# A change to a kernel

A Trainium2 kernel in raw Bass. Each change is traced through the code before it is run; then its result is given, and at the end why.

## The inputs

From the reference program:

~~~python
kernel_name = 'mk_hybrid_d1_jaxref_r8_07a818'
~~~

The reference program's inputs, by name, type and shape:

~~~text
L0_attn_a_hidden_states: float32 [4, 512, 128]
L0_attn_a_W_in: float32 [512, 128]
L0_attn_a_conv_w: float32 [256, 1, 4]
L0_attn_a_conv_b: float32 [256]
L0_attn_a_W_x: float32 [40, 256]
L0_attn_a_W_dt: float32 [256, 8]
L0_attn_a_b_dt: float32 [256]
L0_attn_a_W_out: float32 [128, 256]
L0_attn_a_A_log: float32 [256, 16]
L0_attn_a_D: float32 [256]
L0_attn_b_Wq: float32 [128, 1024]
L0_attn_b_Wkv: float32 [128, 2048]
L0_attn_b_pre_proj: float32 [16, 16]
L0_attn_b_mem_k: float32 [16, 16, 64]
L0_attn_b_mem_v: float32 [16, 16, 64]
L0_attn_b_Wout: float32 [1024, 128]
L0_attn_b_bout: float32 [128]
L0_ffn_Wqkv: float32 [6, 128, 3072]
L0_ffn_q_scale: float32 [6, 64]
L0_ffn_k_scale: float32 [6, 64]
L0_ffn_Wo: float32 [6, 1024, 128]
L0_ffn_ln_g: float32 [6, 128]
L0_ffn_ln_b: float32 [6, 128]
L0_ffn_W1: float32 [6, 128, 682]
L0_ffn_b1: float32 [6, 682]
L0_ffn_W2: float32 [6, 341, 128]
L0_ffn_b2: float32 [6, 128]
~~~

## The kernel

This version passes the check below. Parts that the changes do not touch are left out, as marked.

~~~python
from contextlib import ExitStack
import concourse.bass as bass
import numpy as np
from concourse import mybir
ALU = mybir.AluOpType
ACT = mybir.ActivationFunctionType
AX_X = mybir.AxisListType.X
F32 = mybir.dt.float32
BF16 = mybir.dt.bfloat16
U32 = mybir.dt.uint32
ds = bass.ds
P = 128
B, N, D = 4, 512, 128
H, DH = 16, 64
INNER = H * DH
WIN = 32
DEPTH = LAYERS = 6
HID = 341
PAD = WIN + 1
ROW = PAD + N
TILES = N // P
LT = B * TILES
PAIRS = H // 2
WPT = P // WIN
# ... lines 25 to 35 left out
HCH = [(0, 128), (128, 128), (256, 85)]
def rotary_tables():
    half = np.arange(0, DH, 2, dtype=np.float32)
# ... lines 39 to 44 left out
    scale = base[None, :] ** power[:, None]
    scale = np.concatenate([scale, scale], -1).astype(np.float32)
# ... lines 47 to 97 left out
def ln_scalar(act, k, s, dst, base):
    for b in range(B + 1):
# ... lines 100 to 104 left out
        if b >= 1:
# ... lines 106 to 108 left out
            act.activation(k.ln_std[:, (b - 1) % 2, :], k.psum[:, 2 + (b - 1) % 2, 0:P], ACT.Sqrt,
                           bias=k.eps[:, 0:1]).then_inc(s["ln_sd"], 1)
def ln_vector(dve, k, s, src, dst, base, gain=None, shift=None):
    for stage in range(LN_STAGES):
# ... lines 113 to 117 left out
        if 0 <= b < B:
            std = k.ln_std[:, b % 2, :]
# ... lines 120 to 128 left out
def norm_phase(k, phase):
# ... lines 130 to 132 left out
    with ExitStack() as ctx:
        s = names(ctx, phase, nc, *LN_SEMS)
        k.ln_sq = ctx.enter_context(nc.sbuf_tensor(f"{phase}_ln_sq", [P, 2, N], F32))
        k.ln_std = ctx.enter_context(nc.sbuf_tensor(f"{phase}_ln_std", [P, 2, P], F32))
# ... lines 137 to 146 left out
def load_phase(k, a):
# ... lines 148 to 150 left out
    with ExitStack() as ctx:
# ... lines 152 to 167 left out
        def _(pool):
# ... lines 169 to 181 left out
            band = k.mask_f[:, 0:2 * WIN]
            pool.wait_ge(s["built"], 1 + 7)
            pool.memset(band, 0.0).then_inc(s["built"], 1)
            for w in range(WPT):
                rows = slice(WIN * w, WIN * (w + 1))
                part = k.mask_f[rows, 0:2 * WIN]
# ... lines 188 to 262 left out
STACK = LAYERS * LT
V_DMAS = 10 * 16
EXP_LN = "natural_log_exp_and_others"
def ffn_stack(k, a, phase):
    nc = k.nc
# ... lines 268 to 274 stand in the diff
                  "ff_in", "ff_mean", "ff_centred", "ff_squared", "ff_var", "ff_x", "ff_logged", "ff_y", "ff_polish", "ff_rstd", "ff_wide", "ff_scaled",
                  "ff_gained", "gate_full", "gate_evac", "val_full", "val_evac", "out_full", "out_evac", "scrap")
        def sb(name, shape, dt=F32):
            return ctx.enter_context(nc.sbuf_tensor(f"{phase}_{name}", shape, dt))
        wqkv = sb("wqkv", [P, 3 * INNER])
        wo = sb("wo", [P, PAIRS, D])
        w1 = sb("w1", [P, 2 * HID])
        w2 = sb("w2", [P, 3, D])
        rot = sb("rot", [P, 4, TILES, DH])
# ... lines 284 to 290 stand in the diff
        qT = sb("qT", [P, PAIRS, P])
        kT = sb("kT", [P, PAIRS, 2, WIN + 2 * P])
        v_tok = sb("v_tok", [P, 2, 2, PAIRS, DH])
        v2 = sb("v2", [P, 2, WPT, 2, PAIRS, DH])
        prob = sb("prob", [P, H, 2 * WIN])
        probT = sb("probT", [P, PAIRS, P])
        top = sb("top", [P, H])
        den = sb("den", [P, H])
        rden = sb("rden", [P, H])
        o_tok = sb("o_tok", [P, H, DH])
        oT = sb("oT", [P, PAIRS, P])
        wo_sb = sb("wo_sb", [P, P])
        xn = sb("xn", [P, N])
        ffsq = sb("ffsq", [P, N])
        ffn = sb("ffn", [P, 5, P])
        std = sb("std", [P, P])
        gate = sb("gate", [P, 2, N])
        hid = sb("hid", [P, 3, N])
        psum = k.psum
        qk_bank = psum[:, 0:2, :].rearrange("p a n -> p (a n)").rearrange("p (h e) -> p h e", e=DH)
        sc_bank = psum[:, 4:6, :].rearrange("p a n -> p (a n)").rearrange("p (h w) -> p h w", w=2 * WIN)
        T0, T1, F0, F1 = 2, 3, 6, 7
        def v_sem(slot):
            return s["v_in_even"] if slot == 0 else s["v_in_odd"]
        def v_count(t, j):
            return V_DMAS * (t // 2 + 1 if isinstance(t, int) else (t - j % 2) // 2 + 1)
        def on(g, lag):
            return not isinstance(g, int) or 0 <= g - lag < STACK
        def through(g, lag):
            return min(g - lag, STACK - 1) + 1 if isinstance(g, int) else g - lag + 1
        def wait(eng, sem, count):
            if not isinstance(count, int) or count > 0:
                eng.wait_ge(s[sem], 1 + count)
        def wait_apart(eng, sem, count):
            if not isinstance(count, int) or count > 0:
# ... lines 326 to 337 stand in the diff
                def spread_v(t, slot):
                    v_in = v_sem(slot)
                    wait_apart(sp, "v0_evac", t + 1)
                    wait_apart(sp, "v1_evac", t + 1)
                    wait_apart(sp, "pv_done", t - 1)
                    for par in range(2):
                        r0 = DH * par
                        sp.dma_start(v2[r0:r0 + WIN, slot, 0, par, :, :], v_tok[P - WIN:P, 1 - slot, par, :, :]).then_inc(v_in, 16)
                        sp.dma_start(v2[r0 + WIN:r0 + 2 * WIN, slot, 0, par, :, :], v_tok[0:WIN, slot, par, :, :]).then_inc(v_in, 16)
                        for w in range(1, WPT):
                            sp.dma_start(v2[r0:r0 + 2 * WIN, slot, w, par, :, :], v_tok[WIN * (w - 1):WIN * (w + 1), slot, par, :, :]).then_inc(v_in, 16)
# ... lines 349 to 358 stand in the diff
                        spread_v(LT * L + t, t % 2)
                        if t == 2:
                            wait_apart(sp, "wo_full", LT * L)
                            sp.dma_start(wo[:, :, :], row(a["Wo"], 0, D).rearrange("l (c p) d -> p (l c) d", p=P)).then_inc(s["wo_in"], 16)
                        if t == 6:
# ... lines 364 to 374 left out
                for sem in ("wk_in", "wv_in", "wq_in", "wo_in", "w1_in"):
# ... lines 376 to 380 left out
            def _(pe):
                def turn(bank, src, heads0, sem):
                    for c in range(4):
                        h = heads0 + 2 * c
                        last = pe.transpose(psum[:, bank, c * P:(c + 1) * P], src[:, h:h + 2, :].rearrange("p h e -> p (h e)"), k.ident[:, :])
                    last.then_inc(s[sem], 1)
                def step(L, b, j, g, ff):
                    f = None if ff is None else B * ff[0] + ff[1]
                    first = b == 0 and j == 0
                    def project(which, sem):
                        for n in range(2):
                            last = pe.matmul(psum[:, n, :], xs[:, j % 2, :], wqkv[:, INNER * which + 512 * n:INNER * which + 512 * (n + 1)], start=True, stop=True)
                        last.then_inc(s[sem], 1)
                    def free_v1():
                        wait(pe, "v1_evac", through(g, 1))
                        if f is not None:
                            wait(pe, *(("out_evac", f), ("ff_x", f + 1), ("ff_scaled", f + 1), ("val_evac", 3 * f + 3))[j])
                    def gated(c):
                        h0, m = HCH[c]
# ... lines 400 to 404 left out
                            wait(pe, "ff_gained", f + 1)
                        wait(pe, "gate_evac", n)
                        pe.matmul(psum[0:m, F0, :], w1[:, HID + h0:HID + h0 + m], xn[:, :], start=True, stop=True).then_inc(s["gate_full"], 1)
                        if c == 0:
                            wait(pe, "v1_evac", through(g, 0))
# ... lines 410 to 492 stand in the diff
                                pe.wait_ge(s["wo_in"], 1 + 16 * (L + 1))
                            wait(pe, "v0_evac", through(g, 0))
                            wait(pe, "wo_evac", through(g, 4))
                            if f is not None and j == 2:
                                wait(pe, "gate_evac", 3 * f + 3)
                            for n in range(2):
                                wait(pe, f"ot{n}_evac", through(g, 3))
# ... lines 500 to 539 stand in the diff
                groups(pe, group)
            @block.scalar
            def _(act):
                def copy(out, src):
                    return act.activation(out, src, ACT.Copy)
# ... lines 545 to 592 stand in the diff
                        sj = (j - 1) % 4
                        slot = WIN + P * (sj % 2)
                        if on(g, 2):
                            wait(act, "scores", through(g, 2))
                        for n in range(2):
                            wait(act, f"kt{n}_full", through(g, 1))
                            turned = psum[:, T0 + n, :].rearrange("p (c t) -> p c t", c=4)
                            for par in range(2):
                                rows = slice(DH * par, DH * (par + 1))
                                if sj == 1:
                                    copy(kT[rows, 4 * n:4 * n + 4, par, 0:WIN], turned[rows, :, P - WIN:P])
                                last = copy(kT[rows, 4 * n:4 * n + 4, par, slot:slot + P], turned[rows, :, :])
# ... lines 605 to 652 stand in the diff
            @block.vector
            def _(dve):
                dve.memset(kT[:, :, :, :], 0.0).then_inc(s["zeroed"], 1)
                dve.memset(v2[:, :, :, :, :, :], 0.0).then_inc(s["zeroed"], 1)
                dve.memset(v_tok[:, :, :, :, :], 0.0).then_inc(s["zeroed"], 1)
# ... lines 658 to 668 left out
                def rotate(g, j, half, name):
                    dve.wait_ge(s[f"{name}_sq"], 1 + g + 1)
                    for n in range(2):
                        wait(dve, f"{name}t{n}_full", through(g, 2))
                    cos = rot[:, half, j, :].unsqueeze(1).to_broadcast([P, H, DH])
                    dve.tensor_tensor(rope[:, j % 2, half, :, :], qk_bank, cos, ALU.mult)
                    wait(dve, f"{name}_added", through(g, 1))
# ... lines 676 to 682 stand in the diff
                    def hidden(c):
                        h0, m = HCH[c]
                        n = 3 * f + c
                        if c == 0:
                            wait(dve, "out_full", f)
                        dve.wait_ge(s["gate_evac"], 1 + n + 1)
                        dve.wait_ge(s["val_full"], 1 + n + 1)
                        dve.scalar_tensor_tensor(hid[0:m, c, :], psum[0:m, F1, :], layer_col(k.b1, ff[0], m, 0, c), gate[0:m, c % 2, :],
                                                 ALU.add, ALU.mult).then_inc(s["val_evac"], 1)
                    if on(g, 2):
                        wait(dve, "exp_done", through(g, 2))
                        dve.tensor_reduce(den[:, :], prob[:, :, :], AX_X, ALU.add).then_inc(s["summed"], 1)
                        wait(dve, "summed", through(g, 2))
                        dve.reciprocal(rden[:, :], den[:, :]).then_inc(s["rden_done"], 1)
# ... lines 697 to 709 stand in the diff
                    if f is not None and j == 1:
                        dve.wait_ge(s["ff_wide"], 1 + f + 1)
                        dve.tensor_tensor(xn[:, :], xn[:, :], psum[:, F1, :], ALU.mult).then_inc(s["ff_scaled"], 1)
# ... lines 713 to 726 stand in the diff
                        wait(dve, "top", through(g, 1))
                        for n in range(2):
                            wait(dve, f"pt{n}_full", through(g, 2))
                        dve.tensor_tensor(prob[:, :, :], sc_bank, top[:, :].unsqueeze(2).to_broadcast([P, H, 2 * WIN]), ALU.subtract).then_inc(s["sub_done"], 1)
                def group(L, b, g, ff):
                    for j in range(4):
                        step(L, b, j, g + j, ff)
                groups(dve, group)
            @block.gpsimd
            def _(pool):
                def polished(dst, x, y, z, h, sem, base, done):
                    pool.tensor_tensor(z, y, y, ALU.mult).then_inc(s[sem], 1)
                    wait(pool, sem, base + 1)
                    pool.tensor_tensor(h, z, x, ALU.mult).then_inc(s[sem], 1)
                    wait_apart(pool, sem, base + 2)
                    pool.tensor_scalar(z, h, -0.5, 1.5, ALU.mult, ALU.add).then_inc(s[sem], 1)
                    wait(pool, sem, base + 3)
                    pool.tensor_tensor(dst, y, z, ALU.mult).then_inc(s[done], 1)
                def step(L, b, j, g, ff):
                    f = None if ff is None else B * ff[0] + ff[1]
                    def add(half, name):
# ... lines 748 to 764 stand in the diff
                        wait(pool, "wo_evac", through(g, 3))
# ... lines 766 to 779 stand in the diff
                groups(pool, group)
def layer_vec(x, L):
    return x[:, L:L + 1] if isinstance(L, int) else x[:, ds(L, 1)]
def layer_col(x, L, m, which, c):
# ... lines 784 to 787 left out
def mamba_phase(k, a):
    nc = k.nc
    psum = k.psum
    with ExitStack() as ctx:
# ... lines 792 to 795 left out
        def sb(name, shape, dt=F32):
            return ctx.enter_context(nc.sbuf_tensor(f"mb_{name}", shape, dt))
# ... lines 798 to 940 left out
        with nc.Block() as block:
            @block.tensor
            def _(pe):
                with pe.Fori(0, B) as b:
                    def sums(n):
                        for c in range(CI):
# ... lines 947 to 949 left out
                            pe.matmul(psum[:, 4 + c, :], k.ident[:, :], hc[:, (CI * n + c) % 4, :], start=(n == 0), stop=(n == DS - 1),
                                      skip_group_check=True).then_inc(s["y_full"], 1)
# ... lines 952 to 1046 left out
KEYS = MEM + N
def topk_phase(k, a):
    nc = k.nc
    psum = k.psum
    with ExitStack() as ctx:
        s = names(ctx, "tk", nc, "w_in", "mem_turned", "mem_copied", "scaled", "staged", "proj_full", "proj_evac", "qs_done", "dots", "copied", "added", "m8", "removed",
                  "neg_top", "e_done", "p_done", "pt_full", "pt_evac", "pv_full", "rden", "o_done", "ot_full", "ot_evac", "y_full", "y_done", "scrap")
        def sb(name, shape, dt=F32):
            return ctx.enter_context(nc.sbuf_tensor(f"tk_{name}", shape, dt))
# ... lines 1056 to 1064 left out
        qT = sb("qT", [P, PAIRS, N])
        kT = sb("kT", [P, PAIRS, N])
# ... lines 1067 to 1069 left out
        scores = sb("scores", [P, 2, 2, KEYS])
# ... lines 1071 to 1075 left out
        rden = sb("rden", [P, 2, 1])
        o_tok = sb("o_tok", [P, H, DH])
# ... lines 1078 to 1114 left out
        QK_UNITS, V_UNITS = 4, 2
        TILE_UNITS = QK_UNITS + V_UNITS
# ... lines 1117 to 1122 left out
        def flat(x):
            return x.rearrange("p o e -> p (o e)")
# ... lines 1125 to 1188 left out
                def output(b, pos):
                    pe.wait_ge(s["o_done"], 1 + unit(b, pos + 1, 0, 0))
                    for half in range(2):
                        for c in range(4):
                            hh = 8 * half + 2 * c
                            last = pe.transpose(psum[:, 4 + half, P * c:P * (c + 1)], o_tok[:, hh:hh + 2, :].rearrange("p h e -> p (h e)"), k.ident[:, :])
                        last.then_inc(s["ot_full"], 1)
                    pe.wait_ge(s["ot_evac"], 1 + 2 * (TILES * b + pos) + 2)
                    for c in range(PAIRS):
                        last = pe.matmul(psum[:, 2, H * MEM:H * MEM + P], wout[:, c, :], oT[:, c, :], start=(c == 0), stop=(c == PAIRS - 1))
                    last.then_inc(s["y_full"], 1)
# ... lines 1200 to 1394 left out
        def sb(name, shape, dt=F32):
            return ctx.enter_context(nc.sbuf_tensor(name, shape, dt))
        k = Kit()
        k.nc = nc
        k.psum = ctx.enter_context(nc.psum_tensor("psum", [P, 8, 512], F32))
        k.X, k.XB = (sb(name, [P, B, ROW]) for name in ("X", "XB"))
        k.XA = sb("XA", [P, B + 1, ROW])
        k.ident, k.ident_bf, k.mean_w = sb("ident", [P, P]), sb("ident_bf", [P, P], BF16), sb("mean_w", [P, P])
        k.row_w = sb("row_w", [P, TILES, P])
        k.mask_f, k.causal, k.band = sb("mask_f", [P, P]), sb("causal", [P, P], BF16), sb("band", [P, 2, 8, 2 * WIN], BF16)
        k.eps, k.one, k.magic = sb("eps", [P, 1]), sb("one", [P, 1]), sb("magic", [P, 2 * H], U32)
# ... lines 1406 to 1440 left out
~~~

## The check

Each version is built for the chip and then run in the instruction-level simulator with its race detector on. The run must end, and the outputs must be finite and agree with the reference within bounds. A version can fail by a data race, a semaphore race, a deadlock, NaN or inf, wrong values, a read of memory that it has not written, or a refusal by the build. The simulator fills memory that was never written with NaN and refuses most reads of bytes that still belong to an earlier tile.

## Change 1, to the kernel above

~~~diff
--- before.py
+++ after.py
@@ -268,7 +268,7 @@
     with ExitStack() as ctx:
         s = names(ctx, phase, nc, "wk_in", "wv_in", "wq_in", "wo_in", "w1_in", "w2_in", "tabled", "zeroed",
                   "xs_ready", "k_full", "q_full", "v0_full", "v1_full", "k_sq", "q_sq", "v0_evac", "v1_evac", "v_in_even", "v_in_odd",
-                  "k_rot", "q_rot", "k_ss", "q_ss", "k_added", "q_added", "x_ready", "logged", "y_ready", "polish", "rn_ready", "k_normed", "q_normed",
+                  "k_rot", "q_rot", "k_ss", "q_ss", "k_added", "q_added", "k_clamped", "k_logged", "k_inverse", "k_polish", "k_rn", "k_normed", "q_clamped", "q_logged", "q_inverse", "q_polish", "q_rn", "q_normed",
                   "pt0_full", "pt1_full", "pt0_evac", "pt1_evac", "kt0_full", "kt1_full", "kt0_evac", "kt1_evac",
                   "qt0_full", "qt1_full", "qt0_evac", "qt1_evac", "ot0_full", "ot1_full", "ot0_evac", "ot1_evac",
                   "scores", "top", "sub_done", "exp_done", "summed", "rden_done", "pv_done", "on_done", "wo_full", "wo_evac", "res_done",
@@ -284,7 +284,7 @@
         xs = sb("xs", [P, 2, P])
         sq = sb("sq", [P, 2, H, DH])
         ss = sb("ss", [P, 2 * H])
-        nt = sb("nt", [P, 5, 2 * H])
+        nt = sb("nt", [P, 2, 5, H])
         rn = sb("rn", [P, 2 * H])
         rope = sb("rope", [P, 2, 2, H, DH])
         t2 = sb("t2", [P, 2, H, DH])
@@ -326,12 +326,16 @@
                 wait_alone(eng, s[sem], count, s["scrap"])
         def groups(eng, group):
             for b in range(B):
-                group(0, b, 4 * b, (0, b - 2) if b >= 2 else None)
+                group(0, b, 4 * b, feed_forward(0, b))
             with eng.Fori(1, LAYERS) as L:
                 for b in range(B):
-                    group(L, b, LT * L + 4 * b, (L, b - 2) if b >= 2 else (L - 1, b + 2))
+                    group(L, b, LT * L + 4 * b, feed_forward(L, b))
             for b in range(2):
-                group(LAYERS, b, STACK + 4 * b, (LAYERS - 1, b + 2))
+                group(LAYERS, b, STACK + 4 * b, feed_forward(LAYERS, b))
+        def feed_forward(L, b):
+            if b >= 2:
+                return None if isinstance(L, int) and L == LAYERS else (L, b - 2)
+            return None if isinstance(L, int) and L == 0 else (L - 1, b + 2)
         with nc.Block() as block:
             @block.sync
             def _(sp):
@@ -349,10 +353,10 @@
                 def layer(L):
                     row = lambda x, c0, c1: x[L:L + 1, :, c0:c1] if isinstance(L, int) else x[ds(L, 1), :, c0:c1]
                     flat = lambda x: x.rearrange("l p n -> p (l n)")
+                    wait_apart(sp, "v1_full", LT * L)
+                    sp.dma_start(wqkv[:, 2 * INNER:3 * INNER], flat(row(a["Wqkv"], 2 * INNER, 3 * INNER))).then_inc(s["wv_in"], 16)
                     wait_apart(sp, "k_full", LT * L)
                     sp.dma_start(wqkv[:, INNER:2 * INNER], flat(row(a["Wqkv"], INNER, 2 * INNER))).then_inc(s["wk_in"], 16)
-                    wait_apart(sp, "v1_full", LT * L)
-                    sp.dma_start(wqkv[:, 2 * INNER:3 * INNER], flat(row(a["Wqkv"], 2 * INNER, 3 * INNER))).then_inc(s["wv_in"], 16)
                     wait_apart(sp, "q_full", LT * L)
                     sp.dma_start(wqkv[:, 0:INNER], flat(row(a["Wqkv"], 0, INNER))).then_inc(s["wq_in"], 16)
                     for t in range(LT):
@@ -410,83 +414,91 @@
                             wait(pe, "ff_scaled", f + 1)
                         wait(pe, "val_evac", n)
                         pe.matmul(psum[0:m, F1, :], w1[:, h0:h0 + m], xn[:, :], start=True, stop=True).then_inc(s["val_full"], 1)
-                    if on(g, 0):
-                        if first:
-                            pe.wait_ge(s["wk_in"], 1 + 16 * (L + 1))
-                        wait(pe, "q_rot", through(g, 1))
-                        pe.wait_ge(s["xs_ready"], 1 + g + 1)
-                        project(1, "k_full")
-                    if on(g, 2):
-                        for n in range(2):
-                            if n == 0:
-                                wait(pe, "exp_done", through(g, 2))
-                            if on(g, 3):
-                                wait(pe, f"ot{n}_evac", through(g, 3))
-                            else:
-                                wait(pe, f"qt{n}_evac", through(g, 2))
-                            turn(T0 + n, prob, 8 * n, f"pt{n}_full")
-                    if on(g, 0):
-                        if first:
-                            pe.wait_ge(s["wv_in"], 1 + 16 * (L + 1))
-                        for par in range(2):
-                            if par == 0:
-                                wait(pe, "wo_evac", through(g, 4))
-                                wait(pe, "v0_evac", through(g, 1))
-                            else:
-                                free_v1()
-                            heads = wqkv[:, 2 * INNER:].rearrange("p (c r e) -> p r c e", r=2, e=DH)[:, par, :, :]
-                            pe.matmul(psum[:, F0 + par, :], xs[:, j % 2, :], heads, start=True, stop=True).then_inc(s[f"v{par}_full"], 1)
-                    if on(g, 1):
-                        wait(pe, "k_normed", through(g, 1))
-                        for n in range(2):
-                            if on(g, 2):
+                    def feed(piece):
+                        if f is None:
+                            return
+                        if piece == "mean":
+                            wait(pe, "v1_evac", through(g, 0))
+                            wait(pe, "out_evac", f)
+                            wait(pe, "ff_in", f + 1)
+                            pe.matmul(psum[:, F1, :], k.mean_w[:, :], xn[:, :], start=True, stop=True).then_inc(s["ff_mean"], 1)
+                        if piece == "var":
+                            wait(pe, "ff_squared", f + 1)
+                            for n in range(TILES):
+                                last = pe.matmul(psum[WIN * n:WIN * (n + 1), F1, 0:P], k.mean_w[:, 0:WIN], ffsq[:, P * n:P * (n + 1)], start=True, stop=True)
+                            last.then_inc(s["ff_var"], 1)
+                        if piece == "wide":
+                            wait(pe, "v1_evac", through(g, 0))
+                            wait(pe, "ff_x", f + 1)
+                            wait(pe, "ff_rstd", f + 1)
+                            for n in range(TILES):
+                                last = pe.matmul(psum[:, F1, P * n:P * (n + 1)], k.row_w[:, n, :], std[:, :], start=True, stop=True)
+                            last.then_inc(s["ff_wide"], 1)
+                        if piece == "out":
+                            pe.wait_ge(s["w2_in"], 1 + 16 * 3 * (ff[0] + 1))
+                            wait(pe, "v1_evac", through(g, 0))
+                            wait(pe, "val_evac", 3 * f + 3)
+                            for c, (h0, m) in enumerate(HCH):
+                                last = pe.matmul(psum[:, F1, :], w2[0:m, c, :], hid[0:m, c, :], start=(c == 0), stop=(c == 2))
+                            last.then_inc(s["out_full"], 1)
+                    def keys():
+                        if on(g, 0):
+                            if first:
+                                pe.wait_ge(s["wk_in"], 1 + 16 * (L + 1))
+                            wait(pe, "q_rot", through(g, 1))
+                            project(1, "k_full")
+                    def values():
+                        if on(g, 0):
+                            if first:
+                                pe.wait_ge(s["wv_in"], 1 + 16 * (L + 1))
+                            pe.wait_ge(s["xs_ready"], 1 + g + 1)
+                            for par in range(2):
+                                if par == 0:
+                                    wait(pe, "wo_evac", through(g, 4))
+                                    wait(pe, "v0_evac", through(g, 1))
+                                else:
+                                    free_v1()
+                                heads = wqkv[:, 2 * INNER:].rearrange("p (c r e) -> p r c e", r=2, e=DH)[:, par, :, :]
+                                pe.matmul(psum[:, F0 + par, :], xs[:, j % 2, :], heads, start=True, stop=True).then_inc(s[f"v{par}_full"], 1)
+                    def queries():
+                        if on(g, 0):
+                            if first:
+                                pe.wait_ge(s["wq_in"], 1 + 16 * (L + 1))
+                            wait(pe, "k_rot", g + 1)
+                            project(0, "q_full")
+                    def turn_prob():
+                        if on(g, 2):
+                            wait(pe, "exp_done", through(g, 2))
+                            for n in range(2):
+                                if on(g, 3):
+                                    wait(pe, f"ot{n}_evac", through(g, 3))
+                                else:
+                                    wait(pe, f"qt{n}_evac", through(g, 2))
+                                turn(T0 + n, prob, 8 * n, f"pt{n}_full")
+                    def turn_keys():
+                        if on(g, 1):
+                            wait(pe, "k_normed", through(g, 1))
+                            for n in range(2):
+                                if on(g, 2):
+                                    wait(pe, f"pt{n}_evac", through(g, 2))
+                                turn(T0 + n, rope[:, (j - 1) % 2, 1, :, :], 8 * n, f"kt{n}_full")
+                    def turn_queries():
+                        if on(g, 1):
+                            wait(pe, "q_normed", through(g, 1))
+                            for n in range(2):
+                                wait(pe, f"kt{n}_evac", through(g, 1))
+                                turn(T0 + n, rope[:, (j - 1) % 2, 0, :, :], 8 * n, f"qt{n}_full")
+                    def weigh():
+                        if on(g, 2):
+                            for n in range(2):
                                 wait(pe, f"pt{n}_evac", through(g, 2))
-                            turn(T0 + n, rope[:, (j - 1) % 2, 1, :, :], 8 * n, f"kt{n}_full")
-                    if f is not None and j == 2:
-                        gated(0)
-                    if on(g, 2):
-                        for n in range(2):
-                            wait(pe, f"pt{n}_evac", through(g, 2))
-                        wait(pe, "sub_done", through(g, 2))
-                        pe.wait_ge(v_sem(j % 2), 1 + v_count(g - 2, j))
-                        for c in range(PAIRS):
-                            for w in range(WPT):
-                                last = pe.matmul(psum[WIN * w:WIN * (w + 1), 4 + c // 4, (c % 4) * P:(c % 4 + 1) * P],
-                                                 probT[:, c, WIN * w:WIN * (w + 1)], v2[:, j % 2, w, :, c, :], start=True, stop=True)
-                        last.then_inc(s["pv_done"], 1)
-                    if f is not None and j == 0:
-                        wait(pe, "v1_evac", through(g, 0))
-                        wait(pe, "out_evac", f)
-                        wait(pe, "ff_in", f + 1)
-                        pe.matmul(psum[:, F1, :], k.mean_w[:, :], xn[:, :], start=True, stop=True).then_inc(s["ff_mean"], 1)
-                    if f is not None and j == 1:
-                        wait(pe, "v1_evac", through(g, 0))
-                        wait(pe, "ff_x", f + 1)
-                        wait(pe, "ff_rstd", f + 1)
-                        for n in range(TILES):
-                            last = pe.matmul(psum[:, F1, P * n:P * (n + 1)], k.row_w[:, n, :], std[:, :], start=True, stop=True)
-                        last.then_inc(s["ff_wide"], 1)
-                    if f is not None and j == 2:
-                        gated(1)
-                    if f is not None and j == 3:
-                        pe.wait_ge(s["w2_in"], 1 + 16 * 3 * (ff[0] + 1))
-                        wait(pe, "v1_evac", through(g, 0))
-                        wait(pe, "val_evac", 3 * f + 3)
-                        for c, (h0, m) in enumerate(HCH):
-                            last = pe.matmul(psum[:, F1, :], w2[0:m, c, :], hid[0:m, c, :], start=(c == 0), stop=(c == 2))
-                        last.then_inc(s["out_full"], 1)
-                    if on(g, 0):
-                        if first:
-                            pe.wait_ge(s["wq_in"], 1 + 16 * (L + 1))
-                        pe.wait_ge(s["k_rot"], 1 + g + 1)
-                        project(0, "q_full")
-                    if on(g, 1):
-                        wait(pe, "q_normed", through(g, 1))
-                        for n in range(2):
-                            wait(pe, f"kt{n}_evac", through(g, 1))
-                            turn(T0 + n, rope[:, (j - 1) % 2, 0, :, :], 8 * n, f"qt{n}_full")
-                    if f is not None and j == 2:
-                        gated(2)
+                            wait(pe, "sub_done", through(g, 2))
+                            pe.wait_ge(v_sem(j % 2), 1 + v_count(g - 2, j))
+                            for c in range(PAIRS):
+                                for w in range(WPT):
+                                    last = pe.matmul(psum[WIN * w:WIN * (w + 1), 4 + c // 4, (c % 4) * P:(c % 4 + 1) * P],
+                                                     probT[:, c, WIN * w:WIN * (w + 1)], v2[:, j % 2, w, :, c, :], start=True, stop=True)
+                            last.then_inc(s["pv_done"], 1)
                     def output():
                         if on(g, 3):
                             if b == 0 and j == 3:
@@ -500,40 +512,56 @@
                             for c in range(PAIRS):
                                 last = pe.matmul(psum[:, F0, 0:P], wo[:, c, :], oT[:, c, :], start=(c == 0), stop=(c == PAIRS - 1))
                             last.then_inc(s["wo_full"], 1)
-                    if j != 2:
-                        output()
-                    if on(g, 1):
-                        for n in range(2):
-                            wait(pe, f"kt{n}_evac", through(g, 1))
-                            wait(pe, f"qt{n}_evac", through(g, 1))
+                    def score():
+                        if on(g, 1):
+                            for n in range(2):
+                                wait(pe, f"kt{n}_evac", through(g, 1))
+                                wait(pe, f"qt{n}_evac", through(g, 1))
+                            if on(g, 2):
+                                wait(pe, "on_done", through(g, 2))
+                            sj = (j - 1) % 4
+                            for half in range(2):
+                                pe.matmul(psum[:, 4 + half, :], k.ident_bf[:, :], k.band[:, int(sj == 0), :, :].rearrange("p h w -> p (h w)"),
+                                          start=True, stop=False, skip_group_check=True)
+                            for c in range(PAIRS):
+                                for w in range(WPT):
+                                    t0 = P * (sj % 2) + WIN * w
+                                    last = pe.matmul(psum[WIN * w:WIN * (w + 1), 4 + c // 4, (c % 4) * P:(c % 4 + 1) * P],
+                                                     qT[:, c, WIN * w:WIN * (w + 1)], kT[:, c, :, t0:t0 + 2 * WIN],
+                                                     start=False, stop=True, skip_group_check=True)
+                            last.then_inc(s["scores"], 1)
+                    def turn_output():
                         if on(g, 2):
                             wait(pe, "on_done", through(g, 2))
-                        sj = (j - 1) % 4
-                        for half in range(2):
-                            pe.matmul(psum[:, 4 + half, :], k.ident_bf[:, :], k.band[:, int(sj == 0), :, :].rearrange("p h w -> p (h w)"),
-                                      start=True, stop=False, skip_group_check=True)
-                        for c in range(PAIRS):
-                            for w in range(WPT):
-                                t0 = P * (sj % 2) + WIN * w
-                                last = pe.matmul(psum[WIN * w:WIN * (w + 1), 4 + c // 4, (c % 4) * P:(c % 4 + 1) * P],
-                                                 qT[:, c, WIN * w:WIN * (w + 1)], kT[:, c, :, t0:t0 + 2 * WIN],
-                                                 start=False, stop=True, skip_group_check=True)
-                        last.then_inc(s["scores"], 1)
-                    if j == 2:
+                            for n in range(2):
+                                if on(g, 1):
+                                    wait(pe, f"qt{n}_evac", through(g, 1))
+                                else:
+                                    wait(pe, f"pt{n}_evac", through(g, 2))
+                                turn(T0 + n, o_tok, 8 * n, f"ot{n}_full")
+                    values()
+                    keys()
+                    turn_prob()
+                    if f is not None and j == 2:
+                        gated(0)
+                    else:
+                        feed({0: "mean", 1: "wide", 3: "out"}.get(j))
+                    turn_keys()
+                    weigh()
+                    if f is not None and j == 2:
+                        gated(1)
+                    turn_queries()
+                    queries()
+                    if f is not None and j == 2:
+                        gated(2)
+                        score()
                         output()
-                    if on(g, 2):
-                        wait(pe, "on_done", through(g, 2))
-                        for n in range(2):
-                            if on(g, 1):
-                                wait(pe, f"qt{n}_evac", through(g, 1))
-                            else:
-                                wait(pe, f"pt{n}_evac", through(g, 2))
-                            turn(T0 + n, o_tok, 8 * n, f"ot{n}_full")
-                    if f is not None and j == 0:
-                        wait(pe, "ff_squared", f + 1)
-                        for n in range(TILES):
-                            last = pe.matmul(psum[WIN * n:WIN * (n + 1), F1, 0:P], k.mean_w[:, 0:WIN], ffsq[:, P * n:P * (n + 1)], start=True, stop=True)
-                        last.then_inc(s["ff_var"], 1)
+                    else:
+                        output()
+                        score()
+                        if j == 0:
+                            feed("var")
+                    turn_output()
                 def group(L, b, g, ff):
                     for j in range(4):
                         step(L, b, j, g + j, ff)
@@ -545,48 +573,58 @@
                 def shifted(dst, src, b, t0, n, sem):
                     copy(dst[0:DH, :], src[0:DH, b, t0:t0 + n])
                     copy(dst[DH:P, :], src[DH:P, b, t0 - 1:t0 + n - 1]).then_inc(s[sem], 1)
-                def step(L, b, j, g, ff):
+                def step(L, b, j, g, ff, after):
                     f = None if ff is None else B * ff[0] + ff[1]
                     def flat4(x, n):
                         return x[:, 4 * n:4 * n + 4, :].rearrange("p c t -> p (c t)")
+                    def inverse(name, half, count):
+                        wait(act, f"{name}_clamped", count)
+                        act.activation(nt[:, half, 1, :], nt[:, half, 0, :], ACT.Ln).then_inc(s[f"{name}_logged"], 1)
+                        wait(act, f"{name}_logged", count)
+                        act.activation(nt[:, half, 2, :], nt[:, half, 1, :], ACT.Exp, scale=-0.5).then_inc(s[f"{name}_inverse"], 1)
                     def gelu(c):
                         h0, m = HCH[c]
                         n = 3 * f + c
                         wait(act, "val_evac", n if c == 0 else n - 1)
                         wait_apart(act, "gate_full", n + 1)
                         act.activation(gate[0:m, c % 2, :], psum[0:m, F0, :], ACT.Gelu, bias=layer_col(k.b1, ff[0], m, 1, c)).then_inc(s["gate_evac"], 1)
-                    if on(g, 2):
-                        wait(act, "sub_done", through(g, 2))
-                        act.activation(prob[:, :, :], prob[:, :, :], ACT.Exp).then_inc(s["exp_done"], 1)
-                    if f is not None and j == 0:
-                        wait(act, "val_full", 3 * f)
-                        tiles = LT * ff[0] + TILES * (ff[1] + 1)
-                        wait(act, "res_done", tiles)
-                        shifted(xn, k.XB, ff[1], PAD, N, "ff_in")
-                    if f is not None and j == 1:
-                        x, l, y = (ffn[:, n, :] for n in range(3))
-                        wait(act, "ff_rstd", f)
-                        wait(act, "ff_var", f + 1)
-                        act.activation(x, psum[:, F1, 0:P], ACT.Identity, bias=k.eps[:, 0:1]).then_inc(s["ff_x"], 1)
-                        wait(act, "ff_x", f + 1)
-                        act.activation(l, x, ACT.Ln).then_inc(s["ff_logged"], 1)
-                        wait(act, "ff_logged", f + 1)
-                        act.activation(y, l, ACT.Exp, scale=-0.5).then_inc(s["ff_y"], 1)
-                    if on(g, 0):
-                        wait(act, "k_ss", through(g, 1))
-                        wait(act, "k_full", g + 1)
-                        act.activation(sq[:, 1, :, :], qk_bank, ACT.Square).then_inc(s["k_sq"], 1)
+                    def evacuate(par):
+                        if on(g, 0):
+                            if not isinstance(g, int) or g >= 1:
+                                act.wait_ge(v_sem((j - 1) % 2), 1 + v_count(g - 1, j - 1))
+                            wait(act, f"v{par}_full", g + 1)
+                            copy(v_tok[:, j % 2, par, :, :].rearrange("p c e -> p (c e)"), psum[:, F0 + par, :]).then_inc(s[f"v{par}_evac"], 1)
+                    def square(half, name):
+                        if on(g, 0):
+                            wait(act, f"{name}_ss", through(g, 1))
+                            wait(act, f"{name}_full", g + 1)
+                            act.activation(sq[:, half, :, :], qk_bank, ACT.Square).then_inc(s[f"{name}_sq"], 1)
+                    def exponent():
+                        if on(g, 2):
+                            wait(act, "sub_done", through(g, 2))
+                            act.activation(prob[:, :, :], prob[:, :, :], ACT.Exp).then_inc(s["exp_done"], 1)
+                    def next_rows():
+                        if on(g, -1):
+                            nb = b if j < 3 else (b + 1) % B
+                            if on(g, 1):
+                                wait(act, "q_full", through(g, 1))
+                            if j == 3:
+                                wait(act, "out_evac", B * (L - 1) + nb + 1 if nb else B * L + 1)
+                            shifted(xs[:, (j + 1) % 2, :], k.XA, nb, PAD + P * ((j + 1) % 4), P, "xs_ready")
+                    if on(g, 1):
+                        inverse("q", 0, through(g, 1))
+                    evacuate(0 if j == 2 else 1)
+                    exponent()
+                    square(1, "k")
+                    if j == 2:
+                        evacuate(1)
                     if on(g, 2):
                         wait(act, "pv_done", through(g, 3))
                         for n in range(2):
                             wait(act, f"pt{n}_full", through(g, 2))
                             copy(flat4(probT, n), psum[:, T0 + n, :]).then_inc(s[f"pt{n}_evac"], 1)
-                    if on(g, 0):
-                        if not isinstance(g, int) or g >= 1:
-                            act.wait_ge(v_sem((j - 1) % 2), 1 + v_count(g - 1, j - 1))
-                        for par in range(2):
-                            wait(act, f"v{par}_full", g + 1)
-                            copy(v_tok[:, j % 2, par, :, :].rearrange("p c e -> p (c e)"), psum[:, F0 + par, :]).then_inc(s[f"v{par}_evac"], 1)
+                    if j != 2:
+                        evacuate(0)
                     if f is not None and j == 2:
                         gelu(0)
                     if on(g, 1):
@@ -605,48 +643,56 @@
                             last.then_inc(s[f"kt{n}_evac"], 1)
                     if f is not None and j == 2:
                         gelu(1)
-                    if on(g, 0):
-                        wait(act, "q_ss", through(g, 1))
-                        wait(act, "q_full", g + 1)
-                        act.activation(sq[:, 0, :, :], qk_bank, ACT.Square).then_inc(s["q_sq"], 1)
+                    if j != 2 and on(g, 0):
+                        inverse("k", 1, g + 1)
+                    if on(g, 1):
+                        for n in range(2):
+                            wait(act, f"qt{n}_full", through(g, 1))
+                            copy(flat4(qT, n), psum[:, T0 + n, :]).then_inc(s[f"qt{n}_evac"], 1)
                     if f is not None and j == 0:
                         wait(act, "ff_var", f)
                         wait(act, "ff_centred", f + 1)
                         act.activation(ffsq[:, :], xn[:, :], ACT.Square).then_inc(s["ff_squared"], 1)
-                    if on(g, 1):
-                        for n in range(2):
-                            wait(act, f"qt{n}_full", through(g, 1))
-                            copy(flat4(qT, n), psum[:, T0 + n, :]).then_inc(s[f"qt{n}_evac"], 1)
+                    if j == 2:
+                        next_rows()
+                    square(0, "q")
                     if f is not None and j == 1:
                         wait_apart(act, "ff_scaled", f + 1)
                         act.activation(xn[:, :], xn[:, :], ACT.Identity, bias=layer_vec(k.ln_b, ff[0]), scale=layer_vec(k.ln_g, ff[0])).then_inc(s["ff_gained"], 1)
                     if f is not None and j == 2:
                         gelu(2)
                         act.preload_act_table_set(EXP_LN)
-                    if on(g, -1):
-                        nb = b if j < 3 else (b + 1) % B
-                        if on(g, 1):
-                            wait(act, "q_full", through(g, 1))
-                        if j == 3:
-                            wait(act, "out_evac", B * (L - 1) + nb + 1 if nb else B * L + 1)
-                        shifted(xs[:, (j + 1) % 2, :], k.XA, nb, PAD + P * ((j + 1) % 4), P, "xs_ready")
+                    if j == 2 and on(g, 0):
+                        inverse("k", 1, g + 1)
                     if on(g, 3):
                         wait(act, "res_done", through(g, 4))
                         wait(act, "wo_full", through(g, 3))
                         copy(wo_sb[:, :], psum[:, F0, 0:P]).then_inc(s["wo_evac"], 1)
-                    if on(g, 0):
-                        wait(act, "x_ready", g + 1)
-                        act.activation(nt[:, 1, :], nt[:, 0, :], ACT.Ln).then_inc(s["logged"], 1)
-                        wait(act, "logged", g + 1)
-                        act.activation(nt[:, 2, :], nt[:, 1, :], ACT.Exp, scale=-0.5).then_inc(s["y_ready"], 1)
+                    if j != 2:
+                        next_rows()
+                    if f is not None and j == 0:
+                        x, l, y = (ffn[:, n, :] for n in range(3))
+                        wait(act, "ff_rstd", f)
+                        wait(act, "ff_var", f + 1)
+                        act.activation(x, psum[:, F1, 0:P], ACT.Identity, bias=k.eps[:, 0:1]).then_inc(s["ff_x"], 1)
+                        wait(act, "ff_x", f + 1)
+                        act.activation(l, x, ACT.Ln).then_inc(s["ff_logged"], 1)
+                        wait(act, "ff_logged", f + 1)
+                        act.activation(y, l, ACT.Exp, scale=-0.5).then_inc(s["ff_y"], 1)
+                    if j == 3 and after is not None:
+                        n = B * after[0] + after[1]
+                        wait(act, "val_full", 3 * n)
+                        wait(act, "res_done", LT * after[0] + TILES * (after[1] + 1))
+                        shifted(xn, k.XB, after[1], PAD, N, "ff_in")
                     if on(g, 2):
                         wait(act, "wo_full", through(g, 3))
                         for n in range(2):
                             wait(act, f"ot{n}_full", through(g, 2))
                             copy(flat4(oT, n), psum[:, T0 + n, :]).then_inc(s[f"ot{n}_evac"], 1)
                 def group(L, b, g, ff):
+                    after = feed_forward(L, b + 1) if b + 1 < B else feed_forward(L + 1, 0)
                     for j in range(4):
-                        step(L, b, j, g + j, ff)
+                        step(L, b, j, g + j, ff, after)
                 act.preload_act_table_set(EXP_LN)
                 shifted(xs[:, 0, :], k.XA, 0, PAD, P, "xs_ready")
                 groups(act, group)
@@ -676,7 +722,9 @@
                     sin = rot[:, 2 + half, j, :].rearrange("p (q e) -> p q e", q=2).unsqueeze(1).to_broadcast([P, H, 2, hd])
                     swapped = qk_bank.rearrange("p h (q e) -> p h q e", q=2)[:, :, ::-1, :]
                     dve.tensor_tensor(t2[:, half, :, :].rearrange("p h (q e) -> p h q e", q=2), swapped, sin, ALU.mult).then_inc(s[f"{name}_rot"], 1)
-                    wait(dve, "x_ready", through(g, 1))
+                def sum_squares(g, half, name):
+                    dve.wait_ge(s[f"{name}_sq"], 1 + g + 1)
+                    wait(dve, f"{name}_clamped", through(g, 1))
                     dve.tensor_reduce(ss[:, H * half:H * (half + 1)], sq[:, half, :, :], AX_X, ALU.add).then_inc(s[f"{name}_ss"], 1)
                 def step(L, b, j, g, ff):
                     f = None if ff is None else B * ff[0] + ff[1]
@@ -697,13 +745,8 @@
                     if on(g, 0):
                         if b == 0 and j == 0:
                             tables(L)
+                        sum_squares(g, 1, "k")
                         rotate(g, j, 1, "k")
-                    if on(g, 2):
-                        wait(dve, "rden_done", through(g, 2))
-                        for n in range(2):
-                            wait(dve, f"ot{n}_full", through(g, 3))
-                        wait(dve, "pv_done", through(g, 2))
-                        dve.tensor_tensor(o_tok[:, :, :], sc_bank, rden[:, :].unsqueeze(2).to_broadcast([P, H, DH]), ALU.mult).then_inc(s["on_done"], 1)
                     if f is not None and j == 0:
                         dve.wait_ge(s["ff_mean"], 1 + f + 1)
                         dve.tensor_tensor(xn[:, :], xn[:, :], psum[:, F1, :], ALU.subtract).then_inc(s["ff_centred"], 1)
@@ -713,14 +756,21 @@
                     if f is not None and j == 2:
                         hidden(0)
                         hidden(1)
+                    if on(g, 2):
+                        wait(dve, "rden_done", through(g, 2))
+                        for n in range(2):
+                            wait(dve, f"ot{n}_full", through(g, 3))
+                        wait(dve, "pv_done", through(g, 2))
+                        dve.tensor_tensor(o_tok[:, :, :], sc_bank, rden[:, :].unsqueeze(2).to_broadcast([P, H, DH]), ALU.mult).then_inc(s["on_done"], 1)
+                    if f is not None and j == 2:
+                        hidden(2)
                     if f is not None and j == 3:
                         dve.wait_ge(s["out_full"], 1 + f + 1)
                         dve.scalar_tensor_tensor(k.XA[:, ff[1], PAD:ROW], psum[:, F1, :], layer_vec(k.b2, ff[0]), k.XB[:, ff[1], PAD:ROW],
                                                  ALU.add, ALU.add).then_inc(s["out_evac"], 1)
                     if on(g, 0):
+                        sum_squares(g, 0, "q")
                         rotate(g, j, 0, "q")
-                    if f is not None and j == 2:
-                        hidden(2)
                     if on(g, 1):
                         wait(dve, "scores", through(g, 1))
                         dve.tensor_reduce(top[:, :], sc_bank, AX_X, ALU.max).then_inc(s["top"], 1)
@@ -748,17 +798,29 @@
                         part = rope[:, j % 2, half, :, :]
                         pool.wait_ge(s[f"{name}_rot"], 1 + g + 1)
                         pool.tensor_tensor(part, part, t2[:, half, :, :], ALU.add).then_inc(s[f"{name}_added"], 1)
-                    def norm(half, name):
-                        part = rope[:, j % 2, half, :, :]
-                        pool.wait_ge(s[f"{name}_added"], 1 + g + 1)
+                    def clamp(half, name):
+                        wait_apart(pool, f"{name}_ss", g + 1)
+                        pool.tensor_scalar(nt[:, half, 0, :], ss[:, H * half:H * (half + 1)], 1e-24, None, ALU.max).then_inc(s[f"{name}_clamped"], 1)
+                    def norm(half, name, t, slot):
+                        wait(pool, f"{name}_inverse", t + 1)
+                        part = rope[:, slot, half, :, :]
+                        polished(rn[:, H * half:H * (half + 1)], nt[:, half, 0, :], nt[:, half, 2, :], nt[:, half, 3, :], nt[:, half, 4, :],
+                                 f"{name}_polish", 3 * t, f"{name}_rn")
+                        pool.wait_ge(s[f"{name}_added"], 1 + t + 1)
+                        pool.wait_ge(s[f"{name}_rn"], 1 + t + 1)
                         pool.tensor_tensor(part, part, rn[:, H * half:H * (half + 1)].unsqueeze(2).to_broadcast([P, H, DH]),
                                            ALU.mult).then_inc(s[f"{name}_normed"], 1)
                     if f is not None and j == 1:
                         wait(pool, "ff_wide", f)
                         wait(pool, "ff_y", f + 1)
                         polished(std[:, :], ffn[:, 0, :], ffn[:, 2, :], ffn[:, 3, :], ffn[:, 4, :], "ff_polish", 3 * f, "ff_rstd")
+                    if on(g, 1):
+                        norm(0, "q", g - 1, (j - 1) % 2)
                     if on(g, 0):
+                        clamp(1, "k")
                         add(1, "k")
+                        norm(1, "k", g, j % 2)
+                        clamp(0, "q")
                     if on(g, 3):
                         jj, bb = (j - 3) % 4, (b if j == 3 else (b - 1) % B)
                         t0 = PAD + P * jj
@@ -766,14 +828,6 @@
                         pool.tensor_tensor(k.XB[:, bb, t0:t0 + P], wo_sb[:, :], k.XA[:, bb, t0:t0 + P], ALU.add).then_inc(s["res_done"], 1)
                     if on(g, 0):
                         add(0, "q")
-                        pool.wait_ge(s["k_ss"], 1 + g + 1)
-                        wait_apart(pool, "q_ss", g + 1)
-                        pool.tensor_scalar(nt[:, 0, :], ss[:, :], 1e-24, None, ALU.max).then_inc(s["x_ready"], 1)
-                        pool.wait_ge(s["y_ready"], 1 + g + 1)
-                        polished(rn[:, :], nt[:, 0, :], nt[:, 2, :], nt[:, 3, :], nt[:, 4, :], "polish", 3 * g, "rn_ready")
-                        pool.wait_ge(s["rn_ready"], 1 + g + 1)
-                        norm(1, "k")
-                        norm(0, "q")
                 def group(L, b, g, ff):
                     for j in range(4):
                         step(L, b, j, g + j, ff)
~~~

### Trace

1. Hunks in order.
(a) Names: `x_ready`, `logged`, `y_ready`, `polish`, `rn_ready` go. Ten per-side names (`k_clamped` to `q_rn`) come.
(b) `nt` becomes [P, 2, 5, H], the same bytes.
(c) `groups` uses `feed_forward`.
(d) Sync: `wv_in` loads before `wk_in`.
(e) PE: `values` before `keys`, `xs_ready` waited in `values`. `turn_queries` moves before `queries`, and the FFN pieces move. Banks 0-1, 2-3, 4-5, 6 and 7.
(f) ACT: per-side `inverse`, `evacuate(1)` first except at j=2, `ff_in` at j=3 of the group before, `ff_x` chain at j=0, `next_rows` moved.
(g) DVE: `sum_squares` before `rotate`, `on_done` and `hidden(2)` moved.
(h) Pool: `clamp` and `norm` per side, q's norm one step late.

2. Names. No printed line still uses a removed name. The list grows by five to fewer than 100, against the 256 on the core, of which some are reserved. `nt[:, half, 0, :]` is [P, 16], matching `ss[:, H * half:H * (half + 1)]`. SBUF operands only, legal for ACT and Pool.

3. `feed_forward`. L=0: None, None, (0,0), (0,1). Loop: (L-1,2), (L-1,3), (L,0), (L,1). L=6: (5,2), (5,3). These equal the old pairs.
ACT's `after`: L=0 gives none, (0,0), (0,1), (0,2). The loop gives (L-1,3), (L,0), (L,1), (L,2), the last through `feed_forward(L + 1, 0)`. L=6, b=0 gives (5,3), and b=1 gives None by the int test. That is 3+20+1 = 24 `ff_in` increments for 24 feeds.

4. Can the earlier `ff_in` read XB before it is written, or block? At (L, b=1), j=3, g=16L+7, it waits `res_done` 16L+4, so tile 16L+3 = g-4. Pool does tile g-3 in step g, so g-4 belongs to the step before. For b=0 the count is 16L at g=16L+3, again tile g-4; for b=3 it is 16L+12 at g=16L+15, the same distance. xn's last readers are the matmuls of `gated(2)` at j=2. The wait on `val_full` 3n covers those, and the gate matmul precedes the val matmul on PE. So it neither overtakes nor stalls.

5. The q chain. Step g-1: ACT `square(0,"q")`, DVE `sum_squares` (`q_ss` g), Pool `clamp(0,"q")` (`q_clamped` g). Step g: ACT `inverse("q", 0, through(g,1)=g)` comes first, then Pool `norm(0,"q",g-1,(j-1)%2)` first (after the j=1 polish), then PE `turn_queries` waits `q_normed` g. Pool's `clamp(0,"q")` stands after `norm(1,"k",g-1)`, which needs ACT's `inverse("k")` in step g-1. That inverse lies before the end of ACT's step g-1. No cycle. Tail g=96: on(g,1) holds, count 96, t=95, good.

6. The k chain at j=2. Pool's `norm(1,"k")` blocks until ACT reaches `inverse("k")` after `gelu(2)`. Does anything ACT passes first need Pool beyond that norm? `square(0,"q")` needs `q_full` (PE `queries`, waiting `k_rot` from DVE) and `q_ss` g of the previous tile. `qt_full` needs `q_normed` g, which Pool did first. `gelu(2)` needs `val_evac` 3f+1 (`hidden(0)`) and `gate_full` 3f+3. PE's `gated(2)` needs `gate_evac` 3f+2 and `val_evac` 3f+2 (`hidden(1)`), with DVE between `rotate` k and `on_done`. Nothing there waits for the blocked Pool, so it resolves.

7. Reuse of `nt`, `ss`, `sq`, `rn`. `ss` half k is rewritten after `k_clamped` g, that is after clamp g-1 read it. `nt` 0 is rewritten by Pool after `norm(k,g-1)`, which waited `k_inverse` (Ln and Exp done) and `k_rn` (all four polish operations done). `nt` 1 and 2 are rewritten only after `k_clamped` g+1, later still. `sq` is rewritten after `k_ss` g. `rn` half k at g follows `k_inverse` g+1, which follows ACT's `kt_full` wait, which follows `k_normed` g: ordered by semaphores, not by Pool program order alone. For q the same path runs through `qt_full`. `3 * t` matches three increments per polish.

8. Banks 0-1. `keys(g)` waits `q_rot` g, and the rotate waited `q_sq`, so ACT's and DVE's reads are over. `queries(g)` waits `k_rot` g+1. DVE reads the bank only after `name_sq`, so ACT and DVE do not meet there.

9. Banks 2-3. Sequence pt, kt, qt, ot: each waits the evacuation before it (`pt_evac` g-1, `kt_evac` g, `qt_evac` g, then `ot_evac` g-1 in the next step). In the tail `turn_output` falls back on `pt_evac`. Moving `queries` after `turn_queries` changes none of these.

10. Banks 4-5. `weigh` waits `sub_done` g-1, `on_done` waits `pv_done`, `score` waits `on_done` g-1. At j=2 `on_done` stands after `hidden(1)`, which needs `gated(1)`; PE issues that after `weigh` and before `score`. No cycle. `hidden(2)` then needs `gated(2)`, ahead of `score`.

11. Banks 6-7. v1: `free_v1` waits `out_evac` f, `ff_x` f+1, `ff_scaled` f+1, `val_evac` 3f+3 for j=0..3. At j=1 `evacuate(1)` is the second item of ACT's step: could `ff_x` be behind it? Before the change it sat at j=1, ahead of both v evacuations; now it sits in the j=0 step, so PE's `values` can run. `ff_x` needs `var`, after `score` at j=0, which needs `ff_squared`, issued by ACT before `square(0,"q")`: reachable. `wide` needs `ff_rstd`, Pool's first work at j=1, from `ff_y` at j=0. `mean` at j=0 needs `v1_evac` g+1, ACT's second item. For bank 6, `output` waits `gate_evac` 3f+3 at j=2, and `values` waits `wo_evac`. The F0 waits before `gated(0)` are partly in left-out lines 400 to 404, untouched.

12. v_tok. Both `evacuate` calls wait spread g-1, and `spread_v` waits both evacuations, so order between halves is free. Spread g-1 needs `pv_done` for tile g-3, in PE's step g-1. The Sync queue's load waits at a layer start (`v1_full`, `k_full`, `q_full` 16L) are all met by step 16L-1. Where ACT's first v_tok write is ordered after the DVE memset is not printed; ACT had no printed wait for it before either, and left-out Sync lines precede `layer(0)`.

13. xs: `next_rows` waits `q_full` g. `queries` is still the last xs reader on PE, so tile g-1 is finished. `values` waits `xs_ready` and `keys` follows on the same in-order queue. wv: `v1_full` 16L follows both v matmuls.

14. Activation tables: `inverse("k")` at j=2 stands after `preload_act_table_set(EXP_LN)`. The Trainium skill's ScalarE page says the back end also puts a load before each activation that needs one, so no wrong table.

15. Weighing. No cycle and no unordered pair was found. The riskiest new access is `shifted(xn, k.XB, ...)` at j=3, closed by the waits on `val_full` 3n and `res_done`. Next is the late q norm, closed by `q_inverse` and `q_normed`. What remains is left-out lines. Forecast: the version passes.

Verdict before the run: it passes the check (chance of passing: 80 in 100).

### Result

The version passed the check. It also gave the right result on a Trainium2 chip.

## Why change 1 passed

A near version failed with a data race:

~~~text
RaceCondition: Single-core race (core 0)
READ(f0_xs) without proper synchronization with prior op WRITE(f0_xs) which is Activation instruction #240, but this READ is only synchronized with Activation instructions through #239.
Prior Instruction I-8077 : ACT Activation out=[dt.float32@f0_xs_set:[[256, 64], [1, 128]]] in=[dt.float32@XA_set+33:[[2725, 64], [1, 128]], 0, 1, 0] func=ActivationFunctionType.Copy 
[cut]
~~~

From that version to this one:

~~~diff
--- before.py
+++ after.py
@@ -354,8 +354,8 @@
                     row = lambda x, c0, c1: x[L:L + 1, :, c0:c1] if isinstance(L, int) else x[ds(L, 1), :, c0:c1]
                     flat = lambda x: x.rearrange("l p n -> p (l n)")
+                    wait_apart(sp, "v1_full", LT * L)
+                    sp.dma_start(wqkv[:, 2 * INNER:3 * INNER], flat(row(a["Wqkv"], 2 * INNER, 3 * INNER))).then_inc(s["wv_in"], 16)
                     wait_apart(sp, "k_full", LT * L)
                     sp.dma_start(wqkv[:, INNER:2 * INNER], flat(row(a["Wqkv"], INNER, 2 * INNER))).then_inc(s["wk_in"], 16)
-                    wait_apart(sp, "v1_full", LT * L)
-                    sp.dma_start(wqkv[:, 2 * INNER:3 * INNER], flat(row(a["Wqkv"], 2 * INNER, 3 * INNER))).then_inc(s["wv_in"], 16)
                     wait_apart(sp, "q_full", LT * L)
                     sp.dma_start(wqkv[:, 0:INNER], flat(row(a["Wqkv"], 0, INNER))).then_inc(s["wq_in"], 16)
@@ -447,5 +447,4 @@
                                 pe.wait_ge(s["wk_in"], 1 + 16 * (L + 1))
                             wait(pe, "q_rot", through(g, 1))
-                            pe.wait_ge(s["xs_ready"], 1 + g + 1)
                             project(1, "k_full")
                     def values():
@@ -453,4 +452,5 @@
                             if first:
                                 pe.wait_ge(s["wv_in"], 1 + 16 * (L + 1))
+                            pe.wait_ge(s["xs_ready"], 1 + g + 1)
                             for par in range(2):
                                 if par == 0:
~~~

The order `values()` before `keys()` is where it could most easily have broken. On PE, `values()` is now the first reader of `xs[:, j % 2, :]` in a step, and ACT writes those bytes through `shifted(...)`. At g=0 only the wait on `xs_ready` orders the two. This version places `pe.wait_ge(s["xs_ready"], 1 + g + 1)` in `values()`, ahead of both v matmuls. `project(1, ...)` and `project(0, ...)` come later on the same PE stream, so that one wait covers them too.

The near version kept the wait in `keys()`. Its message reports a read of `f0_xs` not ordered after ACT instruction #240 (I-8077), a Copy from `XA_set+33` into 64 partitions at the start of `xs`. That is the first `copy` of `shifted` for b = 0, t0 = PAD = 33, slot 0. The reader is not printed; likely it is a v matmul, since those alone ran before the wait.

The near diff also swaps the `wv_in` and `wk_in` loads. Each keeps its own semaphore and wait, so that swap likely has no part in the race; alone it was not run.

The rule comes from the code and the message: with no barrier between the accesses, two engines are ordered only by a semaphore wait placed before the later access. The overview skill page says engines synchronize only through semaphores.

The trace in hindsight. The forecast was right. Step 13 decided it: "`values` waits `xs_ready` and `keys` follows on the same in-order queue" is exactly the order the near version lacked. Step 15 ranked the `xn` copy as the riskiest access instead; the near run points to `xs`. Recounts agree: five more names, 84 in all; 3+20+1 = 24 `ff_in` feeds; `res_done` reaching tile g-4; 3 polish increments a tile. Step 11 left part of the bank 6 waits, and step 12 the first `v_tok` write after the memset, to left-out lines; the simulator pass shows no race reported there, and the chip run gave the right result.

To carry over. When a reordering makes a different block the first reader of a shared buffer on an engine, check that the wait for its writer moved into that block, ahead of the read.
